# A change to a kernel

A Trainium2 kernel in raw Bass. Each change is traced through the code before it is run; then its result is given, and at the end why.

## The inputs

The reference program's inputs, by name, type and shape:

~~~text
x: float32 [8, 128, 128]
ctx_1024: float32 [8, 128, 128]
mask_Bx1xSxS2_if1: int32 [8, 1, 128, 128]
mask_BxSx1_ff1: float32 [8, 128, 1]
L0_xattn_Wv: float32 [128, 128]
L0_xattn_bv: float32 [128]
L0_xattn_Wk: float32 [128, 128]
L0_xattn_bk: float32 [128]
L0_xattn_Wq: float32 [128, 128]
L0_xattn_bq: float32 [128]
L0_xattn_Wo: float32 [128, 128]
L0_xattn_bo: float32 [128]
L0_xattn_rel_emb: float32 [128, 128]
L0_ffn_clip_x: float32 [1]
L0_ffn_clip_down: float32 [1]
L0_ffn_w_gate: float32 [352, 128]
L0_ffn_w_up: float32 [352, 128]
L0_ffn_w_down: float32 [128, 352]
L1_xattn_wq_w: float32 [128, 128]
L1_xattn_wq_b: float32 [128]
L1_xattn_wk_w: float32 [128, 128]
L1_xattn_wk_b: float32 [128]
L1_xattn_wv_w: float32 [128, 128]
L1_xattn_wv_b: float32 [128]
L1_xattn_wo_w: float32 [128, 128]
L1_xattn_wo_b: float32 [128]
L1_ffn_wqkv: float32 [2, 128, 1536]
L1_ffn_q_scale: float32 [2, 64]
L1_ffn_k_scale: float32 [2, 64]
L1_ffn_wo: float32 [2, 512, 128]
L1_ffn_ln_g: float32 [2, 128]
L1_ffn_ln_b: float32 [2, 128]
L1_ffn_w1: float32 [2, 128, 682]
L1_ffn_b1: float32 [2, 682]
L1_ffn_w2: float32 [2, 341, 128]
L1_ffn_b2: float32 [2, 128]
~~~

## The kernel

This version passes the check below. Parts that the changes do not touch are left out, as marked.

~~~python
from contextlib import ExitStack
import numpy as np
import concourse.bass as bass
from concourse import mybir
F32 = mybir.dt.float32
BF16 = mybir.dt.bfloat16
I32 = mybir.dt.int32
ALU = mybir.AluOpType
ACT = mybir.ActivationFunctionType
AX = mybir.AxisListType
P = 128
NB = 8
T = NB * P
H, D = 16, 8
G, HG = 2, 8
LH, LD = 8, 64
# ... lines 17 to 30 left out
C_IDENT, C_SHIFT, C_BAND, C_ROWMASK, C_ROT, C_END = 0, 128, 256, 384, 392, 392 + 256
A_WQ, A_WK, A_WV, A_WO, A_BV, A_BO, A_BQK, A_REL, A_AM, A_END = 0, 256, 512, 640, 768, 896, 1024, 1028, 1028 + 512, 1548
# ... lines 33 to 48 left out
def constants():
# ... lines 50 to 59 left out
    base = ((half + np.float32(0.4 * LD)) / np.float32(1.4 * LD)).astype(np.float32)
# ... lines 61 to 63 left out
    sign = np.concatenate([-np.ones(32), np.ones(32)]).astype(np.float32)
# ... lines 65 to 67 left out
def build(nc, x_d, ctxT_d, maskT_d, const_d, l0_d, ffn0_d, l1_d, f_d, out_d):
    with ExitStack() as stack:
        def sb(name, shape, dt=F32):
            return stack.enter_context(nc.sbuf_tensor(name, [P, *shape], dt))
        sems = {}
        def sem(name):
            if name not in sems:
                sems[name] = stack.enter_context(nc.semaphore(name))
            return sems[name]
# ... lines 77 to 85 left out
        ident = const[:, C_IDENT:C_IDENT + P]
# ... lines 87 to 90 left out
        st3 = sb("st3", [3, G, T], BF16)
        stU, stW, stX = (st3[:, k, :, :] for k in range(3))
        rel3 = sb("rel3", [3, G, 256], BF16)
# ... lines 94 to 100 left out
        full = sb("full", [2 * G, T])
# ... lines 102 to 116 left out
        rstd = sb("rstd", [NB])
        w_x1 = rest[:, 0:B_END]
        V1 = st3[:, :, :, :].rearrange("p k g t -> p (k g t)").bitcast(F32)[:, 0:NB * H * (D + 1)]\
# ... lines 120 to 126 stand in the diff
        wdT = sb("wdT", [3, P], BF16)
        wsc = sb("wsc", [7])
        winv = sb("winv", [7])
# ... lines 130 to 140 left out
        lneg = sb("lneg", [2, LH])
        tabs = sb("tabs", [2, 2, 2, LD])
        ss = sb("ss", [2 * LH])
        lss = sb("lss", [2 * LH])
# ... lines 145 to 150 stand in the diff
            names = "abcd"[:len(shape)]
            v = base[:, at:at + size]
            return v if len(shape) == 1 else v.rearrange(f"p ({' '.join(names)}) -> p {' '.join(names)}",
                                                         **dict(zip(names, shape)))
        Z = view(zv[:, :], 0, NB, P)
        VP0 = zv[:, :]
        ps = stack.enter_context(nc.psum_tensor("ps", [P, 8, 512], F32))
# ... lines 158 to 160 left out
        HID0 = view(big, 0, 3, T)
        hq = view(big, 3072, 1536).bitcast(BF16).rearrange("p (a b) -> p a b", a=3)
        xq = view(big, 4608, 512).bitcast(BF16)
        silu = view(big, 5120, 2, 512)
        S1 = view(big, 0, 2, T)
        P1 = view(big, 2048, 2, T)
        HG_ = view(big, 4096, 3, T)
        gelu = view(big, 7168, 4, 256)
        blkf = blk[:, :, :, :, :].rearrange("p a b c d -> p (a b c d)").bitcast(F32)
        OA = full[:, 3, :].rearrange("p (j c) -> p j c", j=2)
        OU = full[:, 3, 0:512].rearrange("p (j c) -> p j c", j=2)
        PA = (view(blkf, 4096, HG, NB, P), view(big, 0, HG, NB, P))
        VPAD = view(blkf, 0, D + 1 + 2 * NB * H * (D + 1))
        kblk = view(blkf, 4096, HG, NB, P)
        R = view(blkf, 0, 2, T)
        SQ = view(blkf, 4096, T)
# ... lines 177 to 184 stand in the diff
        @block.sync
        def _(sp):
            sp.dma_start(X[:, :, :], x_d).then_inc(sem("x_in"), 16)
# ... lines 188 to 201 left out
        def _(pe):
            mm, tr = nc.tensor.matmul, nc.tensor.transpose
            def add(out, l, r, start=False):
                return mm(out, l, r, start=start, stop=False, skip_group_check=True)
            def transpose_norm(k):
                for n in range(NB):
                    pe.wait_ge(sem("y"), NB * k + n + 1)
                    i = tr(ps[:, 6 + n // 4, (n % 4) * P:(n % 4 + 1) * P], Y[:, n, :], ident)
                    if n % 4 == 3:
                        i.then_inc(sem("yT_ps"), 1)
            def project(wx, w, src, g, which):
                for c in range(2):
                    i = mm(ps[:, 2 * which + c, :], wx[:, w + P * g:w + P * (g + 1)],
                           src[:, 512 * c:512 * (c + 1)], start=True, stop=True)
                i.then_inc(sem("proj_ps"), 1)
            def second_keys(c):
                i = mm(ps[:, c, :], w_x1[:, B_WK:B_WK + P], ctxT[:, 512 * c:512 * (c + 1)], start=True, stop=True)
                if c == 1:
                    i.then_inc(sem("proj_ps"), 1)
            def values(a):
                for n in range(NB):
                    i = mm(ps[:, (6, 0)[a] + n // 4, (n % 4) * P:(n % 4 + 1) * P], ctxT[:, P * n:P * (n + 1)],
                           (w_x[:, A_WV:A_WV + P], w_x1[:, B_WV:B_WV + P])[a], start=(n % 4 == 0), stop=True, skip_group_check=True)
                i.then_inc(sem("v_ps"), 1)
            def turn_first_o(h):
                pe.wait_ge(sem("o_norm"), 3 + h)
                pe.wait_ge(sem("proj"), 5)
                for n in range(4 * h, 4 * h + 4):
                    i = tr(ps[:, h, (n % 4) * P:(n % 4 + 1) * P], O[:, n, :], ident)
                i.then_inc(sem("oT_ps"), 1)
            def project_first_o(h):
                pe.wait_ge(sem("oT"), 1 + h)
                for n in range(4 * h, 4 * h + 4):
                    i = mm(ps[:, 2 + h, (n % 4) * P:(n % 4 + 1) * P], OT[:, n, :], w_x[:, A_WO:A_WO + P],
                           start=(n % 4 == 0), stop=True, skip_group_check=True)
                i.then_inc(sem("wo_ps"), 1)
            def turn_second_o(h):
# ... lines 239 to 241 left out
                for n in range(4 * h, 4 * h + 4):
                    i = tr(ps[:, 7, (n % 4) * P:(n % 4 + 1) * P], O[:, n, :], ident)
# ... lines 244 to 336 left out
            pe.wait_ge(sem("expd"), G * NCH - 2)
# ... lines 338 to 356 left out
            mm(ps[:, 5, 192:192 + P], wsc[:, 6:7].to_broadcast([P, P]), ident, start=True, stop=True).then_inc(sem("wqT_ps"), 1)
# ... lines 358 to 364 left out
            def spread_max(k):
                pe.wait_ge(sem("pmax"), k + 1)
                mm(ps[:, 5, 0:P], pmax[:, k:k + 1].to_broadcast([P, P]), ident, start=True, stop=True).then_inc(sem("spread"), 1)
# ... lines 368 to 402 left out
            def scores1(n, c):
# ... lines 404 to 415 left out
                i.then_inc(sem("scores1"), 1)
            def turn1(u):
# ... lines 418 to 420 left out
                for c in range(2):
                    if u >= 1:
                        pe.wait_ge(sem("pt1"), 2 * (u - 1) + c + 1)
                    for j in range(4):
                        i = tr(ps[:, 4 + c, P * j:P * (j + 1)], S1[:, u % 2, P * (4 * c + j):P * (4 * c + j + 1)], ident)
                    i.then_inc(sem("turned1"), 1)
            def weigh1(u):
# ... lines 428 to 430 left out
                for h in range(HG):
# ... lines 432 to 435 left out
                    i = mm(ps[r:r + 2 * (D + 1), 6, P * c:P * (c + 1)], VPAD[:, at:at + 2 * (D + 1)],
                           P1[:, u % 2, P * h:P * (h + 1)],
                           start=(c == 0 and g == 0), stop=True, skip_group_check=True)
                i.then_inc(sem("weighed1"), 1)
            def turn_back(n):
# ... lines 441 to 447 left out
                for k in range(G):
                    i = tr(ps[:, 7, P * k:P * (k + 1)], OU[:, n % 2, P * k:P * (k + 1)], ident)
                i.then_inc(sem("o_back"), 1)
            def turn_first_z():
                pe.wait_ge(sem("o_norm"), 9)
                for n in range(4):
                    pe.wait_ge(sem("z_in"), n + 1)
                    i = tr(ps[:, 7, n * P:(n + 1) * P], Z[:, n, :], ident)
                i.then_inc(sem("zT_ps"), 1)
            def turn_second_z():
                pe.wait_ge(sem("lexp"), 2)
                for n in range(4, NB):
                    pe.wait_ge(sem("z_in"), n + 1)
                    i = tr(ps[:, 4, (n % 4) * P:(n % 4 + 1) * P], Z[:, n, :], ident)
                i.then_inc(sem("zT_ps"), 1)
            def turn_next_z(i, q):
                j = q % 4
                pe.wait_ge(sem("z_down"), q + 1)
                pe.wait_ge(sem("lexp"), 2 * i + 2)
                for n in range(2):
                    t = tr(ps[:, 4, P * n:P * (n + 1)], Z[:, 2 * j + n, :], ident)
                t.then_inc(sem("zT_ps"), 1)
            hidden_done = [0]
            def qkv(i, lo=0, hi=3):
                l, n = divmod(i, NB)
                pe.wait_ge(sem("zT"), n // 4 + 1 if l == 0 else 3 + n // 2)
                if i == 0:
                    pe.wait_ge(sem("less_max"), G * NB - 1 if hi == 2 else G * NB)
                else:
                    pe.wait_ge(sem("qkv_read"), i)
                    pe.wait_ge(sem("rotated"), i)
                if hidden_done[0]:
                    pe.wait_ge(sem("ghid"), 3 * hidden_done[0])
                for c in range(lo, hi):
                    m = mm(ps[:, c, :], hT[:, n, :], w_f[:, l, F_QKV + 512 * c:F_QKV + 512 * (c + 1)], start=True, stop=True)
                    if c >= 1:
                        m.then_inc(sem("qk_ps") if c == 1 else sem("v_tile_ps"), 1)
            def turn_qk(i):
                pe.wait_ge(sem("rope"), i + 1)
# ... lines 487 to 493 stand in the diff
                    for j in range(4):
                        t = tr(ps[:, 5 + c, P * j:P * (j + 1)], R[:, i % 2, P * (4 * c + j):P * (4 * c + j + 1)], ident)
                t.then_inc(sem("qkT_ps"), 1)
            def score(i):
                pe.wait_ge(sem("kT"), i + 1)
                if i >= 1:
                    pe.wait_ge(sem("lexp"), 2 * i)
                for c in range(2):
                    add(ps[:, 3 + c, :], ident_b[:, :],
                        band_b[:, :].rearrange("p (o k) -> p o k", o=1).to_broadcast([P, 4, P]), start=True)
                for h in range(LH):
# ... lines 505 to 521 stand in the diff
                m.then_inc(sem("lwo_ps"), 1)
            def turn_p(i):
# ... lines 524 to 541 stand in the diff
                pe.wait_ge(sem("z"), 2 * q + 2)
                pe.wait_ge(sem("lexp"), 2 * min(i + 1, 2 * NB))
                if i >= 2 * NB:
                    pe.wait_ge(sem("yT"), 6 + q)
                mm(ps[:, 3, 0:P].rearrange("p (n e) -> p n e", n=2), const[:, C_SHIFT:C_SHIFT + P],
                   Z[:, 2 * j:2 * j + 2, 64:128], start=True, stop=True).then_inc(sem("shift_ps"), 1)
            def turn_norm(i, q):
                j = q % 4
                pe.wait_ge(sem("lexp"), 2 * min(i + 1, 2 * NB))
                for n in range(2):
                    pe.wait_ge(sem("y"), 3 * NB + 2 * q + n + 1)
                    t = tr(ps[:, 3, P * n:P * (n + 1)], Y[:, 2 * j + n, :], ident)
                t.then_inc(sem("yT_ps"), 1)
            def hidden_third(q, t, first):
                l, j = divmod(q, 4)
                r = FT1[t]
                for m in range(2):
                    x = mm(ps[0:r, first + t, 256 * m:256 * (m + 1)],
                           w_f[:, l, F_W1 + HID * m + P * t:F_W1 + HID * m + P * t + r],
                           YT[:, 256 * j:256 * (j + 1)], start=(m == 0), stop=True, skip_group_check=True)
                x.then_inc(sem("w1_ps"), 1)
            def hidden_wait(i, q):
                pe.wait_ge(sem("yT"), 7 + q)
                pe.wait_ge(sem("rotated"), min(i + 3, 2 * NB))
# ... lines 566 to 569 left out
            def hidden(i, q):
                hidden_wait(i, q)
                for t in range(3):
# ... lines 573 to 579 stand in the diff
                pe.wait_ge(sem("result"), 3)
                for t, r in enumerate(FT1):
                    pe.wait_ge(sem("ghid"), 22 + t)
                    for n in range(2):
                        m = mm(ps[:, 7, P * n:P * (n + 1)], HG_[0:r, t, P * (6 + n):P * (7 + n)],
                               w_f[0:r, 1, F_W2 + P * t:F_W2 + P * (t + 1)], start=(n == 0 and t == 0), stop=(t == 2),
                               skip_group_check=True)
                m.then_inc(sem("w2_ps"), 1)
            def down(i, q):
# ... lines 589 to 593 left out
                for n in range(2):
                    for t, r in enumerate(FT1):
                        m = mm(ps[:, 7, P * n:P * (n + 1)], HG_[0:r, t, P * (2 * j + n):P * (2 * j + n + 1)],
                               w_f[0:r, l, F_W2 + P * t:F_W2 + P * (t + 1)], start=(n == 0 and t == 0), stop=(t == 2),
                               skip_group_check=True)
# ... lines 599 to 602 left out
            scores1(0, 0)
            scores1(0, 1)
            queries1(1)
            for n in range(NB):
                if n + 1 < NB:
                    scores1(n + 1, 0)
# ... lines 609 to 620 left out
                if n + 1 < NB:
                    scores1(n + 1, 1)
# ... lines 623 to 641 left out
            for i in range(2 * NB):
# ... lines 643 to 654 left out
                if i >= 1:
                    if i >= 5 and i % 2 == 1:
                        q = (i - 5) // 2
# ... lines 658 to 664 stand in the diff
                if i == 0:
                    project_second_o(1)
                if i + 1 < 2 * NB:
# ... lines 668 to 670 left out
                        pe.wait_ge(sem("yT"), 7 + (i - 4) // 2)
                    if i == 1:
                        pe.wait_ge(sem("zT"), 2)
# ... lines 674 to 687 stand in the diff
            shift_tokens(17, 7)
            hidden_third(6, 1, 0)
            hidden_third(6, 2, 0)
# ... lines 691 to 696 left out
        def _(dve):
            v = nc.vector
            done = [0]
            def step(i):
                i.then_inc(sem("dve_steps"), 1)
                done[0] += 1
            def settle():
                dve.wait_ge(sem("dve_steps"), done[0])
# ... lines 705 to 707 left out
            def moments(k, src, lo, hi):
                for n in range(lo, hi):
                    step(v.bn_stats(stats[:, n, :], src[:, n, :]))
                settle()
                for n in range(lo, hi):
                    step(v.bn_aggr(mv[:, n, :], stats[:, n, :]))
                settle()
                v.tensor_scalar(ve[:, lo:hi], mv[:, lo:hi, 1], EPS, None, ALU.add).then_inc(sem("ln_var"), 1)
            def normalise(k, src, dst, name, lo, hi):
# ... lines 717 to 719 left out
                for n in range(lo, hi):
                    v.tensor_scalar(dst[:, n, :], src[:, n, :], mv[:, n, 0:1], rstd[:, n:n + 1],
                                    ALU.subtract, ALU.mult).then_inc(sem(name), 1)
            def newton(x, r, tmp, out):
                step(v.tensor_tensor(tmp[:, 0, :], r, r, ALU.mult))
                settle()
                step(v.scalar_tensor_tensor(tmp[:, 1, :], tmp[:, 0, :], -0.5, x, ALU.mult, ALU.mult))
                settle()
                step(v.scalar_tensor_tensor(out, tmp[:, 1, :], 1.5, r, ALU.add, ALU.mult))
                settle()
# ... lines 730 to 750 left out
            def set_ring(c):
# ... lines 752 to 755 left out
                v.tensor_tensor(ring[:, c % RING, :, :, :, 0:heads].rearrange("p b n q h -> p (b n) q h"),
                                src.to_broadcast([P, 2 * NB, QC, heads]),
                                keep[:, :, :, 0:heads].to_broadcast([P, 2 * NB, QC, heads]),
                                ALU.mult).then_inc(sem("ring"), 1)
            def take_values(a):
                dve.wait_ge(sem("v_ps"), a + 1)
                for c in range(2):
                    rows = VP0[:, D + 1:].rearrange("p (n h d) -> p n h d", n=NB, h=H)
                    i = v.tensor_tensor((rows, V1)[a][:, 4 * c:4 * c + 4, :, 0:D],
                                        ps[:, (6, 0)[a] + c, :].rearrange("p (n h d) -> p n h d", n=4, h=H),
                                        (w_x[:, A_BV:A_BV + P], w_x1[:, B_BV:B_BV + P])[a].rearrange("p (o h d) -> p o h d", o=1, h=H)
                                        .to_broadcast([P, 4, H, D]), ALU.add)
# ... lines 768 to 770 left out
            def divide(g, c):
# ... lines 772 to 776 left out
                step(v.reciprocal(halves, o[:, :, :, D]))
                settle()
                step(v.tensor_tensor(r, r, w_x[:, A_AM + 4 * c:A_AM + 4 * c + 4].rearrange("p (n o) -> p n o", o=1)
                                     .to_broadcast([P, 4, HG]), ALU.mult))
                settle()
                for k in range(2):
                    out = O[:, 4 * c:4 * c + 4, 64 * g:64 * (g + 1)].rearrange("p n (j k d) -> p n j k d", k=2, d=D)
                    i = v.tensor_tensor(out[:, :, :, k, :], o[:, :, k, 0:D].rearrange("p (n j) d -> p n j d", n=4),
                                        halves[:, :, k:k + 1].rearrange("p (n j) o -> p n j o", n=4).to_broadcast([P, 4, 4, D]),
                                        ALU.mult)
# ... lines 787 to 789 left out
            def add_projection(a, c):
# ... lines 791 to 793 left out
                v.tensor_tensor(x, ps[:, (2 + c, 7)[a], :].rearrange("p (n e) -> p n e", n=4), x, ALU.add)\
                    .then_inc(sem("res_added"), 1)
                dve.wait_ge(sem("res_added"), 4 * a + c + 1)
            def quantise(src, inv, tmp, out, name=None):
                step(v.tensor_scalar(tmp, src, inv, MAGIC, ALU.mult, ALU.add))
                settle()
                step(v.tensor_scalar(tmp, tmp, MAGIC - QMAX - 1.0, MAGIC + QMAX, ALU.max, ALU.min))
                settle()
                i = v.tensor_scalar(out, tmp, MAGIC, None, ALU.subtract)
                i.then_inc(sem(name), 1) if name else step(i)
            def quantise_raw(src, inv, tmp, name):
                step(v.tensor_scalar(tmp, src, inv, MAGIC, ALU.mult, ALU.add))
                settle()
                v.tensor_scalar(tmp, tmp, MAGIC - QMAX - 1.0, MAGIC + QMAX, ALU.max, ALU.min).then_inc(sem(name), 1)
            def key_block(h):
                if h == 0:
                    dve.wait_ge(sem("proj"), 5)
                i = v.tensor_scalar(kblk[:, h, :, :], full[:, 0, :].rearrange("p (n t) -> p n t", n=NB),
                                    const[:, C_ROWMASK + h:C_ROWMASK + h + 1], None, ALU.mult)
# ... lines 813 to 816 left out
            def quantise_weight(k):
# ... lines 818 to 825 left out
                settle()
                step(v.tensor_scalar(sc, sc, 1.0 / QMAX, None, ALU.mult))
                settle()
# ... lines 829 to 835 stand in the diff
            dve.wait_ge(sem("x_in"), 16)
            norm(0, X, Y, "y")
            dve.wait_ge(sem("const_in"), 16)
            step(v.tensor_copy(ident_b[:, :], ident))
            step(v.tensor_scalar(negid_b[:, :], ident, -1.0, None, ALU.mult))
# ... lines 841 to 847 left out
            settle()
            step(v.tensor_copy(flat(relW), rest[:, 0:512]))
            settle()
            v.tensor_tensor(flat(relX[64:128]), rest[64:128, 0:512], flat(relW[64:128]), ALU.subtract).then_inc(sem("st_set"), 1)
            dve.wait_ge(sem("mask_in"), 16)
            v.tensor_scalar(pen_b[:, :, :].rearrange("p n q -> p (n q)"), maskT, 0, MASKED,
                            ALU.is_equal, ALU.mult).then_inc(sem("penalties"), 1)
# ... lines 855 to 857 left out
            step(v.scalar_tensor_tensor(rest[:, :], two(0), w_x[:, A_BQK + 2:A_BQK + 3], stU[:, 0, :], ALU.add, ALU.subtract))
            settle()
            step(v.tensor_copy(stW[:, 0, :], rest[:, :]))
            settle()
# ... lines 862 to 864 left out
            v.scalar_tensor_tensor(rest[:, :], two(2), w_x[:, A_BQK:A_BQK + 1], high_b, ALU.add, ALU.subtract)\
# ... lines 866 to 868 left out
            settle()
            step(v.tensor_tensor(part[0:64, 1, :], rest[0:64, :], part[0:64, 0, :], ALU.subtract))
            settle()
            step(v.tensor_copy(part[0:64, 0, :], high_b[0:64, :]))
            settle()
# ... lines 874 to 878 left out
            for c in range(G * NCH):
# ... lines 880 to 886 left out
                if c + RING - 1 < G * NCH:
                    if c >= 1:
                        dve.wait_ge(sem("scores"), c)
                    if c + RING - 1 == NCH:
                        settle()
# ... lines 892 to 939 left out
            v.tensor_scalar(gusc[:, :], wsc[:, 0:6], asc[:, 0:1], None, ALU.mult).then_inc(sem("gu_scale"), 1)
# ... lines 941 to 943 left out
            for u in range(6):
# ... lines 945 to 947 left out
                v.scalar_tensor_tensor(h, ps[0:r, 2 * (u % 2) + 1, :], gusc[0:r, 3 + t:4 + t], silu[0:r, u % 2, :],
                                       ALU.mult, ALU.mult).then_inc(sem("hid"), 1)
                dve.wait_ge(sem("hid"), u + 1)
                step(v.tensor_reduce(hmax[0:r, u:u + 1], h, AX.X, ALU.max, apply_absolute_value=True))
            settle()
# ... lines 953 to 958 left out
            def add_feed_forward(c):
# ... lines 960 to 962 left out
                step(v.scalar_tensor_tensor(t, ps[:, 6 + c, :].rearrange("p (n e) -> p n e", n=4), asc[:, 1:2],
                                            sdrow[:, :].rearrange("p (o e) -> p o e", o=1).to_broadcast([P, 4, P]),
                                            ALU.mult, ALU.mult))
                settle()
                v.tensor_tensor(x, t, x, ALU.add).then_inc(sem("res_added"), 1)
# ... lines 968 to 974 left out
            def divide_batch(n):
# ... lines 976 to 978 left out
                step(v.reciprocal(r, o[:, :, :, D]))
                settle()
                v.tensor_tensor(O[:, n, :].rearrange("p (k x d) -> p x k d", k=2, d=D), o[:, :, :, 0:D],
                                r.rearrange("p x (k o) -> p x k o", o=1).to_broadcast([P, H // 2, 2, D]),
                                ALU.mult).then_inc(sem("o_norm"), 1)
            for u in range(G * NB):
                s = ps[:, 2 * (u % 2):2 * (u % 2) + 2, :].rearrange("p b (h k) -> p (b h) k", k=P)
                dve.wait_ge(sem("scores1"), u + 1)
                step(v.tensor_reduce(m1[:, u % 2, :], s, AX.X, ALU.max))
                settle()
                if u >= 2:
                    dve.wait_ge(sem("turned1"), 2 * (u - 1))
                v.tensor_tensor(S1[:, u % 2, :].rearrange("p (h k) -> p h k", h=HG), s,
                                m1[:, u % 2, :].rearrange("p (h o) -> p h o", o=1).to_broadcast([P, HG, P]),
# ... lines 993 to 1003 left out
            heads = lambda t: t.rearrange("p (s h j) -> p s h j", s=2, h=LH)
            def rotate(i):
                l = i // NB
                dve.wait_ge(sem("squared"), i + 1)
                u = ps[:, 0:2, :].rearrange("p s (h j) -> p s h j", h=LH)
                tab = tabs[:, l, :, :, :].rearrange("p c s (o j) -> p c s o j", o=1)
                if i == 0:
# ... lines 1011 to 1016 stand in the diff
                                     tab[:, 1, :, :, 0:32].to_broadcast([P, 2, LH, 32]), ALU.mult))
# ... lines 1018 to 1031 stand in the diff
                                ALU.mult).then_inc(sem("rope"), 1)
            def largest(i):
                dve.wait_ge(sem("lscores"), i + 1)
                if i >= 2:
                    dve.wait_ge(sem("lexp"), 2 * (i - 1))
                v.tensor_reduce(lneg[:, i % 2, :], ps[:, 3:5, :].rearrange("p b (h k) -> p (b h) k", k=P),
                                AX.X, ALU.max, negate=True).then_inc(sem("lmax"), 1)
            def add_output(i):
                n = i % NB
                dve.wait_ge(sem("lwo_ps"), i + 1)
# ... lines 1042 to 1057 stand in the diff
                    dve.wait_ge(sem("gelu"), 3 * q + t + 1)
                    v.scalar_tensor_tensor(HG_[0:r, t, 256 * j:256 * (j + 1)], ps[0:r, t + 4 * (q == 7), 0:256],
                                           w_f[0:r, l, F_B1 + t:F_B1 + t + 1], gelu[0:r, (3 * q + t) % 4, :],
                                           ALU.add, ALU.mult).then_inc(sem("ghid"), 1)
            def add_down(q):
# ... lines 1063 to 1066 left out
                v.tensor_tensor(z, ps[:, 7, 0:256].rearrange("p (n e) -> p n e", n=2), z, ALU.add)\
# ... lines 1068 to 1071 left out
            def quarter_rows(q):
                normalise(7 + q, O, Y, "y", 2 * (q % 4), 2 * (q % 4) + 2)
# ... lines 1074 to 1079 left out
            for i in range(2 * NB):
                largest(i)
                if i == 0:
# ... lines 1083 to 1096 stand in the diff
                    rotate(i + 2)
                if i == 0:
                    add_projection(1, 1)
                    moments(6, X, 4, NB)
                if i >= 3 and i % 2 == 1:
                    quarter_moments((i - 3) // 2)
# ... lines 1103 to 1109 stand in the diff
            gate(6)
            gate(7)
            add_down(6)
            add_down(7)
        @block.scalar
        def _(act):
            a = nc.scalar.activation
            done = [0]
            def step(i):
                i.then_inc(sem("act_steps"), 1)
                done[0] += 1
            def settle():
                act.wait_ge(sem("act_steps"), done[0])
            def root(x, tmp, out, name):
                step(a(tmp, x, ACT.Ln))
                settle()
# ... lines 1126 to 1135 left out
            def take_projection(k, w, slot, bank, bias, first=None):
                act.wait_ge(sem("proj_ps"), k + 1)
                src = ps[:, bank:bank + 2, :].rearrange("p b c -> p (b c)")
                if first is not None:
                    step(a(first, src, ACT.Identity, bias=w[:, bias:bias + 1]))
                a(full[:, slot, :], src, ACT.Identity, bias=w[:, bias:bias + 1]).then_inc(sem("proj"), 1)
            def take_norm(k, scale=1.0, bias=0.0):
                for c in range(2):
                    act.wait_ge(sem("yT_ps"), 2 * k + c + 1)
                    a(YT[:, 512 * c:512 * (c + 1)], ps[:, 6 + c, :], ACT.Identity, bias=bias, scale=scale)\
                        .then_inc(sem("yT"), 1)
            def take_output(k, c):
                act.wait_ge(sem("oT_ps"), 2 * k + c + 1)
                a(OT[:, 4 * c:4 * c + 4, :], ps[:, (c, 7)[k], :].rearrange("p (n e) -> p n e", n=4), ACT.Copy)\
# ... lines 1150 to 1155 left out
            a(relX[0:64], relU[0:64], ACT.Copy).then_inc(sem("lower"), 1)
            act.wait_ge(sem("proj_ps"), 1)
            a(stU[:, 0, :], ps[:, 0:2, :].rearrange("p b c -> p (b c)"), ACT.Identity,
              bias=w_x[:, A_BQK + 2:A_BQK + 3]).then_inc(sem("proj"), 1)
            take_norm(0)
            act.wait_ge(sem("proj_ps"), 2)
            a(high_b, ps[:, 2:4, :].rearrange("p b c -> p (b c)"), ACT.Identity,
              bias=w_x[:, A_BQK:A_BQK + 1]).then_inc(sem("proj"), 1)
            act.wait_ge(sem("proj"), 2)
            a(part[64:128, 1, :], high_b[64:128, :], ACT.Copy).then_inc(sem("query_high"), 1)
            a(stX[0:64, 0, :], stU[0:64, 0, :], ACT.Copy).then_inc(sem("lower"), 1)
            take_projection(2, w_x, 1, 4, A_BQK + 3, stU[:, 1, :])
            take_projection(3, w_x, 3, 2, A_BQK + 1)
            def take_outputs(g, c):
                act.wait_ge(sem("o_ps"), 2 * g + c + 1)
                a(OA[:, c, :], ps[:, 6 + c, :], ACT.Copy).then_inc(sem("oa_taken"), 1)
# ... lines 1172 to 1183 left out
            for i in range(G * NCH + 2):
# ... lines 1185 to 1187 left out
                if i < G * NCH:
# ... lines 1189 to 1191 left out
                    a(St_b[:, i % 2, :], ps[:, i % 4, :], ACT.Copy).then_inc(sem("st_copied"), 1)
# ... lines 1193 to 1206 left out
            for m in range(2):
                a(wqT[:, m, :], ps[:, 4, 192 * m:192 * m + I0 // 2].bitcast(BF16), ACT.Copy).then_inc(sem("wqT"), 1)
# ... lines 1209 to 1211 left out
            for t, r in enumerate(FT0):
                a(wdT[0:r, t, :], ps[0:r, 5, 64 * t:64 * (t + 1)].bitcast(BF16), ACT.Copy).then_inc(sem("wqT"), 1)
            norm_root(2)
            a(sdrow[:, :], ps[:, 5, 192:192 + P], ACT.Copy).then_inc(sem("wqT"), 1)
            take_norm(1)
            nc.scalar.preload_act_table(ACT.Silu)
            for c in range(2):
                act.wait_ge(sem("xq_raw"), c + 1)
                a(xq[:, 512 * c:512 * (c + 1)], YT[:, 512 * c:512 * (c + 1)], ACT.Identity, bias=less_magic[:, :])\
# ... lines 1221 to 1229 left out
            for c in range(2):
                for t, r in enumerate(FT0):
                    act.wait_ge(sem("hq_raw"), 3 * c + t + 1)
                    a(hq[0:r, t, 512 * c:512 * (c + 1)], HID0[0:r, t, 512 * c:512 * (c + 1)], ACT.Identity,
                      bias=less_magic[0:r, :]).then_inc(sem("hq"), 1)
            for c in range(2):
                norm_root(3 + c)
                act.wait_ge(sem("yT_ps"), 5 + c)
                a(YT[:, 512 * c:512 * (c + 1)], ps[:, 6 + c, :], ACT.Identity, bias=0.0, scale=1.0).then_inc(sem("yT"), 1)
                act.wait_ge(sem("proj_ps"), 6 + c)
                a(full[:, 2, 512 * c:512 * (c + 1)], ps[:, 4 + c, :], ACT.Identity, bias=w_x1[:, B_BQK:B_BQK + 1])\
                    .then_inc(sem("proj"), 1)
            def take_turned_z(h):
                act.wait_ge(sem("zT_ps"), h + 1)
                z = ps[:, (7, 4)[h], :].rearrange("p (n t) -> p n t", n=4)
                step(a(hT[0:64, 4 * h:4 * h + 4, :], z[0:64], ACT.Copy))
                a(hT[64:128, 4 * h:4 * h + 4, 1:P], z[64:128, :, 0:P - 1], ACT.Copy).then_inc(sem("zT"), 1)
            def take_next_z(q):
# ... lines 1248 to 1250 left out
                step(a(hT[0:64, 2 * j:2 * j + 2, :], z[0:64], ACT.Copy))
                a(hT[64:128, 2 * j:2 * j + 2, 1:P], z[64:128, :, 0:P - 1], ACT.Copy).then_inc(sem("zT"), 1)
# ... lines 1253 to 1257 left out
            def take_v(i):
                act.wait_ge(sem("v_tile_ps"), i + 1)
                if i >= 3:
                    act.wait_ge(sem("lo_ps"), i - 2)
                a(VL[:, i % 3, :, 0:LD], ps[:, 2, :].rearrange("p (h d) -> p h d", h=LH), ACT.Copy)\
                    .then_inc(sem("qkv_read"), 1)
            def head_root(i):
# ... lines 1265 to 1274 stand in the diff
                    act.wait_ge(sem("lscores"), i - 1)
                step(a(QT[:, i % 2, :, :], ps[:, 5, :].rearrange("p (j t) -> p j t", j=4), ACT.Copy))
                a(KT[:, i % 2, :, :], ps[:, 6, :].rearrange("p (j k) -> p j k", j=4), ACT.Copy).then_inc(sem("kT"), 1)
            def exponential(i):
                act.wait_ge(sem("lmax"), i + 1)
                if i >= 2:
                    act.wait_ge(sem("pT_ps"), 2 * (i - 1))
                for c in range(2):
# ... lines 1283 to 1289 stand in the diff
                    act.wait_ge(sem("pT_ps"), 2 * i + c + 1)
                    if i >= 2:
                        act.wait_ge(sem("lo_ps"), i - 1)
                    a(P1[:, i % 2, 512 * c:512 * (c + 1)], ps[:, 5 + c, :], ACT.Copy).then_inc(sem("p_turned"), 1)
            def take_lower_half(q):
                j = q % 4
                act.wait_ge(sem("z"), 2 * q + 2)
                step(a(O[:, 2 * j:2 * j + 2, 0:64], Z[:, 2 * j:2 * j + 2, 0:64], ACT.Copy))
            def take_shifted_half(q):
                j = q % 4
                settle()
                act.wait_ge(sem("shift_ps"), q + 1)
                a(O[:, 2 * j:2 * j + 2, 64:128], ps[:, 3, 0:P].rearrange("p (n e) -> p n e", n=2), ACT.Copy)\
                    .then_inc(sem("halves"), 1)
            def take_quarter_norm(q):
                l, j = divmod(q, 4)
                act.wait_ge(sem("yT_ps"), 7 + q)
                a(YT[:, 256 * j:256 * (j + 1)], ps[:, 3, 0:256], ACT.Identity, bias=w_f[:, l, F_LN + 1:F_LN + 2],
                  scale=w_f[:, l, F_LN:F_LN + 1]).then_inc(sem("yT"), 1)
            def take_gelu(q):
                l = q // 4
                for t, r in enumerate(FT1):
# ... lines 1312 to 1315 left out
                    a(gelu[0:r, u % 4, :], ps[0:r, t + 4 * (q == 7), 256:512], ACT.Gelu,
                      bias=w_f[0:r, l, F_B1 + 3 + t:F_B1 + 4 + t]).then_inc(sem("gelu"), 1)
            def take_batch(n):
# ... lines 1319 to 1321 left out
                a(OU[:, n % 2, :], ps[:, 6, 0:2 * P], ACT.Copy).then_inc(sem("o_taken"), 1)
            U = G * NB
            for u in range(U + 1):
                if u >= 1:
                    w = u - 1
                    for c in range(2):
# ... lines 1328 to 1330 left out
                        a(P1[:, w % 2, 512 * c:512 * (c + 1)], ps[:, 4 + c, :], ACT.Copy).then_inc(sem("pt1"), 1)
# ... lines 1332 to 1336 left out
                if u < U:
                    act.wait_ge(sem("less_max"), u + 1)
                    a(S1[:, u % 2, :], S1[:, u % 2, :], ACT.Exp, scale=SOFT).then_inc(sem("exp1"), 1)
                if u >= 3 and u % 2 == 1:
                    take_batch((u - 3) // 2)
# ... lines 1342 to 1348 stand in the diff
            take_batch(7)
            head_root(0)
            square(1)
            take_v(1)
            take_turned_qk(0)
            head_root(1)
# ... lines 1355 to 1360 stand in the diff
                if i + 2 < 2 * NB:
                    square(i + 2)
# ... lines 1363 to 1367 left out
                    take_turned_z(1)
                if i >= 3 and i % 2 == 1:
# ... lines 1370 to 1377 stand in the diff
                    take_v(i + 2)
                take_turned_p(i)
# ... lines 1380 to 1388 left out
            take_turned_o(2 * NB - 1)
# ... lines 1390 to 1397 left out
        def _(pool):
            g_ = nc.gpsimd
            row = lambda t: t.rearrange("p (o e) -> p o e", o=1).to_broadcast([P, NB, P])
            g_.memset(VP0, 0.0).then_inc(sem("values_zeroed"), 1)
            pool.wait_ge(sem("values_zeroed"), 1)
            g_.memset(VP0[:, D + 1:].rearrange("p (r c) -> p r c", c=2 * (D + 1))[:, :, D:D + 1], 1.0)\
                .then_inc(sem("value_ones"), 1)
            def add_bias(k, bo, y):
                pool.wait_ge(sem("y"), y)
                g_.tensor_tensor(X[:, :, :], X[:, :, :], row(bo), ALU.add).then_inc(sem("bias_added"), 1)
# ... lines 1408 to 1411 left out
            g_.memset(VPAD, 0.0).then_inc(sem("rows_zeroed"), 1)
            pool.wait_ge(sem("rows_zeroed"), 1)
            pool.wait_ge(sem("v"), 2)
            g_.tensor_copy(VPAD[:, D + 1:].rearrange("p (r c) -> p r c", c=2 * (D + 1))[:, :, 0:D + 1],
# ... lines 1416 to 1419 left out
            g_.memset(hT[64:128, :, 0:1], 0.0).then_inc(sem("h_zeroed"), 1)
# ... lines 1421 to 1424 left out
            for l in range(2):
                sc = w_f[:, l, F_SC:F_SC + P].rearrange("p (s j) -> p s j", s=2)
                g_.tensor_tensor(tabs[:, l, 0, :, :], rot[:, 0], sc, ALU.mult).then_inc(sem("pool_steps"), 1)
# ... lines 1428 to 1437 stand in the diff
                i = g_.tensor_tensor(z, z, bias_row(w_f[:, l, F_B2:F_B2 + P]), ALU.add)
                if l == 1:
                    i.then_inc(sem("z_bias1"), 1)
                    pool.wait_ge(sem("z_bias1"), j + 1)
                    i = g_.tensor_tensor(z, z, x, ALU.add)
# ... lines 1443 to 1476 left out
~~~

## The check

Each version is built for the chip and then run in the instruction-level simulator with its race detector on. The run must end, and the outputs must be finite and agree with the reference within bounds. A version can fail by a data race, a semaphore race, a deadlock, NaN or inf, wrong values, a read of memory that it has not written, or a refusal by the build. The simulator fills memory that was never written with NaN and refuses most reads of bytes that still belong to an earlier tile.

## Change 1, to the kernel above

~~~diff
--- before.py
+++ after.py
@@ -120,7 +120,6 @@
             .rearrange("p (n h d) -> p n h d", n=NB, h=H)
         less_magic = sb("less_magic", [1])
         ymax = sb("ymax", [2])
-        ones = sb("ones", [P])
         wq_i = sb("wq_i", [2, 3, P], BF16)
         wd_i = sb("wd_i", [I0], BF16)
         wqT = sb("wqT", [2, I0], BF16)
@@ -145,6 +144,7 @@
         lr0 = sb("lr0", [2 * LH])
         lnt = sb("lnt", [2, 2 * LH])
         lr = sb("lr", [2 * LH])
+        lsum = sb("lsum", [2, LH])
         lrec = sb("lrec", [LH])
         def view(base, at, *shape):
             size = int(np.prod(shape))
@@ -177,8 +177,7 @@
         T2 = view(blkf, 5120, T)
         QT = view(blkf, 6144, 2, 4, P)
         KT = view(blkf, 7168, 2, 4, P)
-        VL = view(blkf, 9216, 3, LH, LD + 1)
-        LO = view(blkf, 10776, 2, 512)
+        VL = view(blkf, 9216, 3, LH, LD)
         LOT = full[:, 0, 0:512].rearrange("p (a b) -> p a b", a=4)
         hT = full[:, 1, :].rearrange("p (n t) -> p n t", n=NB)
         block = stack.enter_context(nc.Block())
@@ -487,7 +486,7 @@
                 if i == 0:
                     pe.wait_ge(sem("o_taken"), 8)
                 elif i >= 2:
-                    pe.wait_ge(sem("lo_norm"), i - 1)
+                    pe.wait_ge(sem("loT"), i - 1)
                 else:
                     pe.wait_ge(sem("kT"), i)
                 for c in range(2):
@@ -505,17 +504,12 @@
                     d, j = 64 * (h % 2), h // 2
                     m = add(ps[:, 3 + h % 2, P * j:P * (j + 1)], QT[d:d + 64, i % 2, j, :], KT[d:d + 64, i % 2, j, :])
                 m.then_inc(sem("lscores"), 1)
-            def turn_o(i):
-                pe.wait_ge(sem("lo_norm"), i + 1)
+            def project_o(i):
+                pe.wait_ge(sem("loT"), i + 1)
                 if i >= 1:
                     pe.wait_ge(sem("z"), i)
                 else:
                     pe.wait_ge(sem("res_added"), 6)
-                for j in range(4):
-                    t = tr(ps[:, 7, P * j:P * (j + 1)], LO[:, i % 2, P * j:P * (j + 1)], ident)
-                t.then_inc(sem("loT_ps"), 1)
-            def project_o(i):
-                pe.wait_ge(sem("loT"), i + 1)
                 for j in range(4):
                     m = mm(ps[:, 7, 0:P], LOT[:, j, :], w_f[:, i // NB, F_WO + P * j:F_WO + P * (j + 1)],
                            start=(j == 0), stop=(j == 3))
@@ -524,18 +518,18 @@
                 if i + 1 < 2 * NB:
                     pe.wait_ge(sem("kT"), i + 2)
                 for c in range(2):
-                    pe.wait_ge(sem("lexp"), 2 * i + c + 1)
+                    pe.wait_ge(sem("p_norm"), 2 * i + c + 1)
                     for j in range(4):
                         t = tr(ps[:, 5 + c, P * j:P * (j + 1)], S1[:, i % 2, P * (4 * c + j):P * (4 * c + j + 1)], ident)
                     t.then_inc(sem("pT_ps"), 1)
             def weigh(i):
                 pe.wait_ge(sem("qkv_read"), i + 1)
+                pe.wait_ge(sem("p_turned"), 2 * i + 2)
                 for h in range(LH):
-                    if h % 4 == 0:
-                        pe.wait_ge(sem("p_turned"), 2 * i + h // 4 + 1)
-                    s = 2 * (h % 4) + h // 4
-                    m = mm(ps[:, 5 + h // 4, 65 * (h % 4):65 * (h % 4 + 1)], P1[:, i % 2, P * h:P * (h + 1)],
-                           VL[:, i % 3, s, :], start=(h % 4 == 0), stop=True, skip_group_check=True)
+                    j, c = h // 2, h % 2
+                    m = mm(ps[64 * c:64 * (c + 1), 5, P * j:P * (j + 1)], VL[:, i % 3, h, :],
+                           P1[:, i % 2, P * (4 * c + j):P * (4 * c + j + 1)],
+                           start=(j == 0), stop=True, skip_group_check=True)
                 m.then_inc(sem("lo_ps"), 1)
             def shift_tokens(i, q):
                 j = q % 4
@@ -573,7 +567,7 @@
                     hidden_third(q, t, 0)
             def last_hidden():
                 pe.wait_ge(sem("yT"), 14)
-                pe.wait_ge(sem("lo_norm"), 2 * NB)
+                pe.wait_ge(sem("loT"), 2 * NB)
                 for t in range(3):
                     hidden_third(7, t, 4)
             def last_down():
@@ -658,7 +652,7 @@
                         pe.wait_ge(sem("z_down") if q < 4 else sem("result"), q + 1 if q < 4 else q - 3)
                         if q < 4:
                             turn_next_z(i, q)
-                    turn_o(i - 1)
+                    project_o(i - 1)
                 if i >= 4 and i % 2 == 0:
                     turn_norm(i, (i - 4) // 2)
                 turn_p(i)
@@ -674,14 +668,11 @@
                     if 5 <= i <= 11 and i % 2 == 1:
                         pe.wait_ge(sem("zT"), 3 + (i - 5) // 2)
                     score(i + 1)
-                if i >= 1:
-                    project_o(i - 1)
                 if i >= 4 and i % 2 == 0:
                     hidden(i, (i - 4) // 2)
                 weigh(i)
             pe.wait_ge(sem("halves"), 7)
             turn_norm(16, 6)
-            turn_o(2 * NB - 1)
             hidden_wait(16, 6)
             hidden_third(6, 0, 0)
             project_o(2 * NB - 1)
@@ -829,7 +820,6 @@
                 step(v.reciprocal(inv, sc))
                 settle()
                 quantise(src, inv, tmp, out, "wq")
-            step(v.memset(ones[:, :], 1.0))
             step(v.memset(less_magic[:, :], -MAGIC))
             step(v.memset(wsc[:, :], 1.0))
             step(v.memset(hmax[:, :], 0.0))
@@ -1011,6 +1001,8 @@
                     dve.wait_ge(sem("tables"), 1)
                 if i >= 2:
                     dve.wait_ge(sem("qkT_ps"), i - 1)
+                if i >= 1:
+                    dve.wait_ge(sem("pair_sum"), i)
                 step(v.tensor_tensor(heads(R[:, i % 2, :]), u, tab[:, 0].to_broadcast([P, 2, LH, LD]), ALU.mult))
                 t2 = heads(T2)
                 step(v.tensor_tensor(t2[:, :, :, 0:32], u[:, :, :, 32:64],
@@ -1018,14 +1010,12 @@
                 v.tensor_tensor(t2[:, :, :, 32:64], u[:, :, :, 0:32],
                                 tab[:, 1, :, :, 32:64].to_broadcast([P, 2, LH, 32]), ALU.mult)\
                     .then_inc(sem("rotated"), 1)
-                settle()
-                dve.wait_ge(sem("rotated"), i + 1)
-                step(v.tensor_tensor(R[:, i % 2, :], R[:, i % 2, :], T2, ALU.add))
                 step(v.tensor_reduce(ss[:, :], SQ.rearrange("p (h j) -> p h j", j=LD), AX.X, ALU.add))
                 settle()
                 v.tensor_scalar(ss[:, :], ss[:, :], 1e-24, None, ALU.max).then_inc(sem("ss"), 1)
             def unit_norm(i):
                 dve.wait_ge(sem("root"), i + 1)
+                dve.wait_ge(sem("pair_sum"), i + 1)
                 newton(ss[:, :], lr0[:, :], lnt, lr[:, :])
                 r = R[:, i % 2, :].rearrange("p (h j) -> p h j", j=LD)
                 v.tensor_tensor(r, r, lr[:, :].rearrange("p (h o) -> p h o", o=1).to_broadcast([P, 2 * LH, LD]),
@@ -1042,16 +1032,14 @@
                 if i >= NB:
                     dve.wait_ge(sem("z_down"), n // 2 + 1)
                 v.tensor_tensor(Z[:, n, :], ps[:, 7, 0:P], Z[:, n, :], ALU.add).then_inc(sem("z"), 1)
-            def divide_output(i):
-                dve.wait_ge(sem("lo_ps"), i + 1)
-                o = ps[:, 5:7, 0:260].rearrange("p b (h d) -> p b h d", h=4)
-                step(v.reciprocal(lrec[:, :].rearrange("p (b h) -> p b h", b=2), o[:, :, :, LD]))
-                settle()
-                if i >= 2:
-                    dve.wait_ge(sem("loT_ps"), i - 1)
-                v.tensor_tensor(LO[:, i % 2, :].rearrange("p (h b d) -> p b h d", b=2, h=4), o[:, :, :, 0:LD],
-                                lrec[:, :].rearrange("p (b h o) -> p b h o", b=2, h=4).to_broadcast([P, 2, 4, LD]),
-                                ALU.mult).then_inc(sem("lo_norm"), 1)
+            def normalise_p(i, c):
+                dve.wait_ge(sem("lexp"), 2 * i + c + 1)
+                r = lrec[:, 4 * c:4 * c + 4]
+                step(v.reciprocal(r, lsum[:, i % 2, 4 * c:4 * c + 4]))
+                settle()
+                p = S1[:, i % 2, 512 * c:512 * (c + 1)].rearrange("p (h k) -> p h k", h=4)
+                v.tensor_tensor(p, p, r.rearrange("p (h o) -> p h o", o=1).to_broadcast([P, 4, P]), ALU.mult)\
+                    .then_inc(sem("p_norm"), 1)
             def gate(q):
                 l, j = divmod(q, 4)
                 for t, r in enumerate(FT1):
@@ -1083,14 +1071,14 @@
                     divide_batch(7)
                 if i >= 5 and i % 2 == 1:
                     gate((i - 5) // 2)
-                if i >= 1:
-                    divide_output(i - 1)
                 if 2 <= i + 1 < 2 * NB:
                     unit_norm(i + 1)
+                if i >= 4 and i % 2 == 0:
+                    quarter_rows((i - 4) // 2)
+                normalise_p(i, 0)
                 if i >= 5 and i % 2 == 1:
                     add_down((i - 5) // 2)
-                if i >= 4 and i % 2 == 0:
-                    quarter_rows((i - 4) // 2)
+                normalise_p(i, 1)
                 if i == 1:
                     normalise(6, X, Z, "z_in", 4, NB)
                 if i + 2 < 2 * NB:
@@ -1103,7 +1091,6 @@
                 if i >= 1:
                     add_output(i - 1)
             quarter_rows(6)
-            divide_output(2 * NB - 1)
             add_output(2 * NB - 1)
             quarter_moments(7)
             quarter_rows(7)
@@ -1265,10 +1252,10 @@
                 act.wait_ge(sem("ss"), i + 1)
                 root(ss[:, :], lss[:, :], lr0[:, :], "root")
             def take_turned_o(i):
-                act.wait_ge(sem("loT_ps"), i + 1)
+                act.wait_ge(sem("lo_ps"), i + 1)
                 if i >= 1:
                     act.wait_ge(sem("lwo_ps"), i)
-                a(LOT, ps[:, 7, :].rearrange("p (j t) -> p j t", j=4), ACT.Copy).then_inc(sem("loT"), 1)
+                a(LOT, ps[:, 5, :].rearrange("p (j t) -> p j t", j=4), ACT.Copy).then_inc(sem("loT"), 1)
             def take_turned_qk(i):
                 act.wait_ge(sem("qkT_ps"), i + 1)
                 if i >= 2:
@@ -1283,7 +1270,7 @@
                     for j in range(4):
                         k = 4 * c + j
                         e = a(S1[:, i % 2, P * k:P * (k + 1)], ps[:, 3 + c, P * j:P * (j + 1)], ACT.Exp,
-                              bias=lneg[:, i % 2, k:k + 1])
+                              bias=lneg[:, i % 2, k:k + 1], accum_out=lsum[:, i % 2, k:k + 1])
                     e.then_inc(sem("lexp"), 1)
             def take_turned_p(i):
                 for c in range(2):
@@ -1342,7 +1329,7 @@
                 if u == 11:
                     take_output(1, 0)
                 if u == 15:
-                    act.wait_ge(sem("local_zeroed"), 1)
+                    act.wait_ge(sem("scores1"), G * NB)
                     square(0)
                 if u == 16:
                     take_v(0)
@@ -1355,6 +1342,8 @@
             for i in range(2 * NB):
                 if i >= 3 and i % 2 == 1:
                     take_lower_half((i - 3) // 2)
+                if i >= 1:
+                    take_turned_o(i - 1)
                 exponential(i)
                 if i == 1:
                     norm_root(6)
@@ -1370,8 +1359,6 @@
                     take_shifted_half((i - 3) // 2)
                 if 5 <= i <= 11 and i % 2 == 1:
                     take_next_z((i - 5) // 2)
-                if i >= 1:
-                    take_turned_o(i - 1)
                 if i >= 4 and i % 2 == 0:
                     take_quarter_norm((i - 4) // 2)
                 if i + 2 < 2 * NB:
@@ -1428,10 +1415,15 @@
                 for k in (0, 32):
                     i = g_.tensor_tensor(tabs[:, l, 1, :, k:k + 32], rot[:, 1, :, k:k + 32], sc[:, :, 32 - k:64 - k], ALU.mult)
                     i.then_inc(sem("tables") if l == 1 and k == 32 else sem("pool_steps"), 1)
-            pool.wait_ge(sem("scores1"), G * NB)
-            g_.memset(VL[:, :, :, LD:LD + 1], 1.0).then_inc(sem("local_zeroed"), 1)
             bias_row = lambda t: t.rearrange("p (o e) -> p o e", o=1).to_broadcast([P, 2, P])
+            def sum_pairs(i):
+                pool.wait_ge(sem("rotated"), i + 1)
+                g_.tensor_tensor(R[:, i % 2, :], R[:, i % 2, :], T2, ALU.add).then_inc(sem("pair_sum"), 1)
+            for i in range(4):
+                sum_pairs(i)
             for q in range(8):
+                for i in range(4 + 2 * q, min(6 + 2 * q, 2 * NB)):
+                    sum_pairs(i)
                 l, j = divmod(q, 4)
                 z, x = Z[:, 2 * j:2 * j + 2, :], X[:, 2 * j:2 * j + 2, :]
                 pool.wait_ge(sem("halves"), q + 1)
~~~

### Trace

1. Hunks in order.
   - `ones` is dropped and `lsum` [2, LH] added.
   - `VL` becomes [3, LH, LD] and `LO` goes.
   - `turn_qk` waits `loT` instead of `lo_norm`.
   - `turn_o` goes; `project_o` takes its waits (bank 7).
   - `turn_p` waits `p_norm`; `weigh` writes a transposed output into bank 5.
   - `last_hidden` waits `loT`.
   - The PE loop calls `project_o(i - 1)` early.
   - `rotate` waits `pair_sum` and loses its R + T2 add; `unit_norm` waits `pair_sum`.
   - `divide_output` becomes `normalise_p`; `quarter_rows` moves up.
   - ACT: `take_turned_o` reads bank 5 and is issued earlier; Exp gains `accum_out`; `square(0)` waits `scores1`.
   - Pool: the `VL` memset goes and `sum_pairs` comes.

2. Space and views. `ones` frees 512 bytes per partition and `lsum` takes 64. `VL` covers blkf 9216 to 10752, below the old end of `LO`. `take_v` writes `VL[:, i % 3, :, 0:LD]`, now the whole slot, so no element is read unwritten. No printed line still reads the 65th column or `ones`.

3. Is the head order in `weigh` right? Formerly P1 block h used value head `s = 2*(h%4)+h//4`. Now h=0 gives c=0, j=0, block 0; h=1 gives block 4; h=5 gives c=1, j=2, block 6; h=7 gives block 7. Under the old formula block 4 maps to s=1, block 6 to s=5 and block 7 to s=7, so the pairing agrees. The product is VL.T @ P1: 64 value columns by 128 queries at partitions 64c, columns 128j. Row 64c+d of block j is feature 128j+64c+d, which is what `LOT[:, j, :]` against `F_WO + P * j` needs.

4. Do the two start flags clear each other? `start=(j == 0)` fires for h=0 on partitions 0-63 and for h=1 on partitions 64-127. The Trainium skill's PSUM page says a first matmul clears bits over the bank times only the quadrants written. These are quadrants 0-1 and 2-3, and later j use fresh columns, so they overwrite. The 64-column outputs start at 0 or 64, legal column tiles.

5. Bank 5 reuse.
   - `turn_p(i)` writes banks 5 and 6, ACT copies both, and `weigh(i)` waits `p_turned >= 2i+2` before writing bank 5.
   - ACT reads it after `lo_ps >= i+1`.
   - `turn_qk(i)` waits `loT >= i-1`, meaning the read for tile i-2. Tile 1 waits `kT` 1, before any `weigh`; tile 2 waits `loT` 1.
   - `turn_p(15)` has no kT wait, but `project_o(14)` stands before it and waits `loT >= 15`.
   - `last_hidden` writes banks 4-6 after `loT` 16, and ACT's bank-6 copy precedes that. All ordered.

6. Bank 7 and LOT. `project_o(i)` waits `z >= i`, so `add_output(i-1)` has read bank 7; i=0 waits `res_added` 6, after `add_projection(1, 1)`. `down` at an odd i comes after `project_o(i-2)` as before; its waits are left out, but its last predecessor on the bank is unchanged. The `z_down`/`result` wait stands before the early `project_o(i-1)`. LOT is rewritten only after `lwo_ps >= i`.

7. New `lsum`. Each Exp writes column 4c+j, and `normalise_p` reads columns 4c to 4c+3 after `lexp >= 2i+c+1`. Only the fourth Exp increments, and the skill's PSUM page says ScalarE's queue is strict FIFO; the previous S1 handover used the same fourth increment. Could a slot be overwritten early? `exponential(i)` waits `lmax >= i+1`; `largest(i)` is issued after `normalise_p(i-2, 1)`, whose reciprocal was settled. Is an initial value needed? The skill describes a sum along the free dimension delivered as an output, which asks for no seed; the printed lines do not contradict that. Every row contains exp(0) at its maximum, so the reciprocal is finite.

8. S1 and `lrec`. The normalised S1 is written in place; `turn_p` waits `p_norm >= 2i+c+1`. The next Exp into the slot waits `pT_ps >= 2(i-1)`. Reuse of `lrec` in trip i+1 waits `lexp` of i+1, which follows `take_turned_o(i)` on ACT, hence `weigh(i)`, hence `p_norm` of i. A settle separates reciprocal from use.

9. R and T2 between DVE and Pool. DVE writes R, then T2's two halves; only the third write raises `rotated`. Does Pool see the first two? Same-engine FIFO, with one last increment for several writes, as `divide` also does. `rotate(i)` waits `pair_sum >= i` before rewriting T2, and `qkT_ps >= i-1` before R. `unit_norm(i)` waits `pair_sum >= i+1`. The removed settle guarded only the moved add; SQ's reduce is independent, and a settle stands before the `ss` clamp. Pool operands are all SBUF.

10. Pool trip counts: tiles 0-3, then q=0 gives 4,5; q=3 gives 10,11; q=5 gives 14,15; q=6 gives range(16,16) and q=7 range(18,16), both empty. The total is 16. Can this cycle?
    - `sum_pairs(5)` needs `rotate(5)` in DVE trip 3, which needs `pair_sum` 5 (tile 4).
    - Then Pool waits `halves` 1, raised in ACT trip 3.
    - `unit_norm(6)` is in DVE trip 5, after that. For general q the gap is the same two trips.
    - `add_down(q)` in trip 5+2q finds the Pool bias work reachable.

11. Other orderings, trip i=7.
    - ACT `take_turned_o(6)` needs `weigh(6)` (end of PE trip 6) and `lwo_ps` 6 (`project_o(5)`, PE trip 6). Then `exponential(7)` needs `largest(7)`.
    - DVE runs `normalise_p(7, 0)` before `add_down(1)`; PE is waiting for `z_down` 2, but `lexp` 15 needs nothing further from PE, so no cycle.
    - At even i, `quarter_rows` before `normalise_p` needs its root. `turn_norm` already preceded `turn_p` on PE, so that root could not depend on this trip's turned P.
    - At the end, `take_turned_o(15)` itself waits only for `lo_ps` 16 and `lwo_ps` 15.

12. Removed Pool gate. `square(0)` writes SQ (4096 to 5120), inside `kblk`; it now waits `scores1 >= 16` directly. `take_v(0)` follows on ACT. `rotate(0)` waits `squared`, and R[1] over the last VPAD words waits `square(1)`, issued after `take_batch(7)`. Closed.

13. Weighing. No step left a fault. The riskiest access is Pool's read-modify-write of R beside `rotate` and `unit_norm`, closed by `dve.wait_ge(sem("pair_sum"), i)` and its twin. The residual doubts are the accumulator output and the left-out waits of `down` and `square`. The forecast is a pass.

Verdict before the run: it passes the check (chance of passing: 82 in 100).

### Result

The version passed the check. It also gave the right result on a Trainium2 chip.

## Why change 1 passed

A near version deadlocked:

~~~text
DeadlockException: Deadlock detected!
simulate(): machine quiescent with 32 timeline(s) still parked — deadlock:
  Core 0: PE is stuck at I-4032 (Matmult, kernel.py:553): lo_norm (Sem184) is 0 and must be >= 16. Nothing found on this core adds to it.
  Core 0: ACT is stuck at I-6683 (EventSemaphore, just before kernel.py:1303): w1_ps (Sem180) is 21 and must be >= 22. PE I-4033 (Matmult, kernel.py:553) would add
~~~

From that version to this one:

~~~diff
--- before.py
+++ after.py
@@ -568,5 +568,5 @@
             def last_hidden():
                 pe.wait_ge(sem("yT"), 14)
-                pe.wait_ge(sem("lo_norm"), 2 * NB)
+                pe.wait_ge(sem("loT"), 2 * NB)
                 for t in range(3):
                     hidden_third(7, t, 4)
~~~

The easiest place to break was the wait in `last_hidden`. The change deletes `divide_output`, whose multiply held `.then_inc(sem("lo_norm"), 1)`. Rule, from the code: a `wait_ge` for a count above its semaphore's value ends only if some instruction left in the program raises that semaphore.

The kept line is `pe.wait_ge(sem("loT"), 2 * NB)`. `take_turned_o` raises `loT` once per tile, so it reaches 16 after tile 15. `hidden_third(7, t, 4)` then writes banks 4, 5 and 6. By `loT` 16, ACT has copied bank 5's output. Bank 6's last read, the turned P, precedes `weigh(15)` through `p_turned`. Bank 4's scores were read before `lexp` 32, on which that P depends.

The near version still waited on `lo_norm`. Its message says `lo_norm (Sem184) is 0 and must be >= 16` and "Nothing found on this core adds to it". Quarters 0 to 6 give 7 × 3 = 21 `w1_ps` increments. ACT, likely in `take_gelu(7)`, needed a 22nd, which I-4033 behind the blocked I-4032 would have raised. The two versions differ only in that wait. The near version's run on a chip: not run.

The trace in hindsight. The forecast was right. Step 5 decided it, with "`last_hidden` writes banks 4-6 after `loT` 16"; step 11 names the waits of `take_turned_o(15)` itself, and the run shows that the count is reached. No step searched for remaining waits on the deleted `lo_norm`, the near version's fault.

Step 12 is false in "R[1] over the last VPAD words": `VPAD` has 9 + 2304 = 2313 words and R[1] covers 1024 to 2047, so the last 265 lie beyond it.

Step 6 (`down`), step 10 (Pool's bias work), step 11 (the root in `normalise`) and step 12 (`square`) rest on left-out lines; step 7's unseeded accumulator was a guess. The simulator pass and the right chip result settle that these gave correct results in those runs.

To carry over. When a change deletes the only instruction that raises a semaphore, look for every remaining wait on that name, tail code outside the loop included, and check that the substitute reaches the count and still follows the last reads of the banks it guards.
